# A change to a kernel

A Trainium2 kernel in Tile for eight cores. Each change is traced through the code before it is run; then its result is given, and at the end why.

## The inputs

From the reference program:

~~~python
kernel_name = 'mk_adaln_d1_jaxref_r4_1663d6'
~~~

The reference program's inputs, by name, type and shape, before any split over the cores:

~~~text
L0_attn_hidden_states: bfloat16 [2, 2048, 512]
L0_attn_in_proj_w: bfloat16 [2048, 512]
L0_attn_conv_w: bfloat16 [1024, 1, 4]
L0_attn_conv_b: bfloat16 [1024]
L0_attn_x_proj_w: bfloat16 [160, 1024]
L0_attn_dt_proj_w: bfloat16 [1024, 128]
L0_attn_dt_proj_b: bfloat16 [1024]
L0_attn_A_log: bfloat16 [1024, 16]
L0_attn_D: bfloat16 [1024]
L0_attn_out_proj_w: bfloat16 [512, 1024]
L0_ffn_factors: bfloat16 [8, 512, 512]
L0_ffn_bias: bfloat16 [512]
L0_c: bfloat16 [2, 512]
L0_wmod: bfloat16 [512, 3072]
~~~

## The kernel

This version passes the check below.

~~~python
from contextlib import ExitStack
import numpy as np
import concourse.bass as bass
from concourse import mybir
BF = mybir.dt.bfloat16
F32 = mybir.dt.float32
AF = mybir.ActivationFunctionType
ALU = mybir.AluOpType
GROUPS = [list(range(8))]
W8 = ("core_a", "core_b", "hbm")
P = 128
NST = 16
EPS = 1e-5
NCH = 4
TC = 512
H = 256
NG = NCH * NST
def input_shard_spec():
    return {
        "L0_attn_hidden_states": ("core_a", None, None),
        "L0_attn_x_proj_w": (None, W8),
        "L0_attn_dt_proj_w": (W8, None),
        "L0_attn_dt_proj_b": (W8,),
        "L0_attn_A_log": (W8, None),
        "L0_attn_D": (W8,),
        "L0_attn_out_proj_w": (None, W8),
        "L0_ffn_factors": (None, W8, None),
        "L0_wmod": (None, W8),
    }
def kernel(tc, ins, outs):
    nc = tc.nc
    x = ins["L0_attn_hidden_states"]
    out = outs[0]
    ident_dram = nc.inline_tensor(np.eye(P, dtype=np.float32), name="ident_f32")
    table_np = np.zeros((8, 4), np.float32)
    for r in range(8):
        table_np[r, r // 4] = 1.0
        table_np[r, 2] = 0.0 if r % 4 == 0 else 1.0
    table_dram = nc.inline_tensor(table_np, name="core_table")
    with ExitStack() as es:
        const = es.enter_context(tc.sbuf_pool(name="const", bufs=1))
        work = es.enter_context(tc.sbuf_pool(name="work", bufs=2))
        small = es.enter_context(tc.sbuf_pool(name="small", bufs=4))
        bcp = es.enter_context(tc.sbuf_pool(name="bcp", bufs=2))
        scp = es.enter_context(tc.sbuf_pool(name="scp", bufs=3))
        psm = es.enter_context(tc.psum_pool(name="psm", bufs=3))
        psb = es.enter_context(tc.psum_pool(name="psb", bufs=2))
        psy = es.enter_context(tc.psum_pool(name="psy", bufs=1))
        es.enter_context(tc.manual_schedule())
        open_colls = []
        ncoll = [0]
        def exchange(dst, src, **word):
            while open_colls:
                yield
            open_colls.append(1)
            ncoll[0] += 1
            with tc.collective(replica_groups=GROUPS, shared_outs=[dst], sems=1, stream=f"x{ncoll[0] % 4}") as cc:
                yield
                (recv,) = cc.sems
                inc = cc.remote_dma_broadcast_einops(dst, src, remote_sem=recv, **word)
                cc.wait_inc(recv, inc, acquire=[dst])
            open_colls.pop()
            yield
        def gather(dst, src, pat="R p f -> S p R f"):
            return exchange(dst, src, repeat=pat)
        def a2a(dst, src, pat="R p S f -> S p R f"):
            return exchange(dst, src, rearrange=pat)
        def run(g):
            for _ in g:
                pass
        zero1 = const.tile([P, 1], F32, name="zero1")
        nc.vector.memset(zero1[:], 0.0)
        warm = const.tile([P, 1], F32, name="warm")
        nc.scalar.activation(warm[:], zero1[:], AF.Silu)
        identf = const.tile([P, P], F32, name="identf")
        nc.scalar.dma_start(out=identf[:], in_=ident_dram[:, :])
        cmod = const.tile([8, P], BF, name="cmod")
        nc.scalar.dma_start(out=cmod[:], in_=ins["L0_c"][:, :].rearrange("b (k p) -> (b k) p", p=P))
        wmod = bcp.tile([P, 4, 384], BF, name="wmod", tag="Ct")
        nc.scalar.dma_start(out=wmod[:], in_=ins["L0_wmod"][:, :].rearrange("(k p) n -> p k n", p=P))
        pid = nc.sync.partition_id()
        q = pid % 4
        win = bcp.tile([P, 2, 512], BF, name="win", tag="Bt")
        xr = [const.tile([P, 512], BF, name=f"xr{c}") for c in range(NCH)]
        def load_x(c):
            for par in range(2):
                nc.sync.dma_start(
                    out=xr[c][par * 64:par * 64 + 64, :],
                    in_=x[0, bass.ds(q * P + c * TC, P), :].rearrange("(j two) h -> two j h", two=2)[par])
        nc.sync.dma_start(out=win[:, 0, :], in_=ins["L0_attn_in_proj_w"][bass.ds(pid * P, P), :])
        load_x(0)
        xh = const.tile([P, 512], BF, name="xh")
        nc.vector.memset(xh[:], 0.0)
        for c in range(NCH):
            o = (q * P + 2045) % 2048 if c == 0 else q * P + (c * TC - 3)
            nc.sync.dma_start(out=xh[32 * c:32 * c + 3, :], in_=x[0, bass.ds(o, 3), :])
        tab = const.tile([P, 4], F32, name="tab")
        nc.sync.dma_start(out=tab[:], in_=table_dram[bass.ds(pid, 1), :].rearrange("a b -> (a b)").partition_broadcast(P))
        nc.sync.dma_start(out=win[:, 1, :], in_=ins["L0_attn_in_proj_w"][bass.ds(pid * P + 1024, P), :])
        convw = const.tile([P, 8, 4], BF, name="convw")
        nc.scalar.dma_start(out=convw[:], in_=ins["L0_attn_conv_w"][:, :, :].rearrange("(k p) o t -> p k (o t)", p=P))
        convb = const.tile([8, P], BF, name="convb")
        nc.scalar.dma_start(out=convb[:], in_=ins["L0_attn_conv_b"][:].rearrange("(k p) -> k p", p=P))
        wxp0 = const.tile([P, P], BF, name="wxp0")
        nc.scalar.dma_start(out=wxp0[:], in_=ins["L0_attn_x_proj_w"][0:P, :])
        wxp1 = const.tile([32, P], BF, name="wxp1")
        nc.scalar.dma_start(out=wxp1[:], in_=ins["L0_attn_x_proj_w"][P:160, :])
        dtw = const.tile([P, P], BF, name="dtw")
        nc.sync.dma_start(out=dtw[:], in_=ins["L0_attn_dt_proj_w"][:, :])
        dtb = const.tile([P, 1], BF, name="dtb")
        nc.sync.dma_start(out=dtb[:], in_=ins["L0_attn_dt_proj_b"][:].rearrange("(p o) -> p o", o=1))
        alog = const.tile([P, NST], BF, name="alog")
        nc.sync.dma_start(out=alog[:], in_=ins["L0_attn_A_log"][:, :])
        dvec = const.tile([P, 1], BF, name="dvec")
        nc.sync.dma_start(out=dvec[:], in_=ins["L0_attn_D"][:].rearrange("(p o) -> p o", o=1))
        for c in range(1, NCH):
            load_x(c)
        wout = const.tile([P, 4, P], BF, name="wout")
        nc.sync.dma_start(out=wout[:], in_=ins["L0_attn_out_proj_w"][:, :].rearrange("(k p) e -> p k e", p=P))
        biasr = const.tile([1, 512], BF, name="biasr")
        nc.sync.dma_start(out=biasr[:], in_=ins["L0_ffn_bias"][:].rearrange("(o e) -> o e", o=1))
        epst = const.tile([P, 1], F32, name="epst")
        nc.gpsimd.memset(epst[:], EPS)
        nhalf = const.tile([P, 1], F32, name="nhalf")
        nc.gpsimd.memset(nhalf[:], -0.5)
        ident = const.tile([P, P], BF, name="ident")
        nc.vector.tensor_copy(ident[:], identf[:])
        ones = const.tile([P, P], F32, name="ones")
        onesb = const.tile([16, P], BF, name="onesb")
        S = [const.tile([P, 4, 2, H + 2], BF, name=f"S{g}") for g in range(4)]
        def ln_stats(src, rows, on_pool):
            st = small.tile([P, 6], F32, name="st")
            nc.vector.bn_stats(st[:rows], src)
            mvt = small.tile([P, 2], F32, name="mvt")
            nc.vector.bn_aggr(mvt[:rows], st[:rows])
            rs = small.tile([P, 1], F32, name="rs")
            if on_pool:
                ve = small.tile([P, 1], F32, name="ve")
                nc.gpsimd.tensor_tensor(out=ve[:rows], in0=mvt[:rows, 1:2], in1=epst[:rows], op=ALU.add)
                nc.gpsimd.tensor_tensor(out=rs[:rows], in0=ve[:rows], in1=nhalf[:rows], op=ALU.pow)
            else:
                lv = small.tile([P, 1], F32, name="ve")
                nc.scalar.activation(lv[:rows], mvt[:rows, 1:2], AF.Ln, bias=epst[:rows])
                nc.scalar.activation(rs[:rows], lv[:rows], AF.Exp, scale=-0.5)
            return mvt, rs
        def normalize(src, rows, dst, st):
            nc.vector.tensor_scalar(out=dst, in0=src, scalar1=st[0][:rows, 0:1], scalar2=st[1][:rows],
                                    op0=ALU.subtract, op1=ALU.mult)
        mods = const.tile([P, 6], F32, name="mods")
        modall = const.tile([P, 8, 6], F32, name="modall")
        gmod = gather(modall[:], mods[:])
        next(gmod)
        ctp = psm.tile([P, 8], BF, name="ctp", tag="mm")
        nc.tensor.transpose(ctp[:], cmod[:], ident[0:8, 0:8])
        csil = const.tile([P, 8], BF, name="csil")
        nc.scalar.activation(csil[:], ctp[:], AF.Silu)
        WT = [const.tile([P, 8, 512], BF, name=f"WT{a}") for a in range(2)]
        wt_my = [const.tile([P, 512], BF, name=f"wt_my{a}") for a in range(2)]
        def transpose_w(a):
            tp = psm.tile([P, 512], BF, name="tpw", tag="mm")
            for k in range(4):
                nc.tensor.transpose(tp[:, k * P:(k + 1) * P], win[:, a, k * P:(k + 1) * P], ident[:])
            return tp
        tp0 = transpose_w(0)
        modp = psm.tile([P, 3, 2], F32, name="modp", tag="mm")
        for j in range(3):
            for k in range(4):
                nc.tensor.matmul(modp[:, j, :], lhsT=wmod[:, k, j * P:(j + 1) * P],
                                 rhs=csil[:, k::4], start=(k == 0), stop=(k == 3))
        nc.vector.tensor_copy(wt_my[0][:], tp0[:])
        nc.vector.tensor_copy(mods[:], modp[:].rearrange("p j b -> p (j b)"))
        run(gmod)
        gW = gather(WT[0][:], wt_my[0][:])
        run(gW)
        xnA = work.tile([P, 1, 512], BF, name="xnA", tag="e1", bufs=1)
        st0 = ln_stats(xr[0][:], P, True)
        sth = ln_stats(xh[:], P, True)
        XPT = const.tile([P, 8, 160], BF, name="XPT")
        xp_my = const.tile([P, 160], BF, name="xp_my")
        gX = gather(XPT[:], xp_my[:])
        next(gX)
        normalize(xr[0][:], P, xnA[:, 0, :], st0)
        normalize(xh[:], P, xh[:], sth)
        xhn = xh
        cbp = psm.tile([P, 8], BF, name="cbp", tag="mm")
        nc.tensor.transpose(cbp[:], convb[:], ident[0:8, 0:8])
        cbt = const.tile([P, 8], F32, name="cbt")
        nc.vector.tensor_copy(cbt[:], cbp[:])
        convwf = const.tile([P, 32], F32, name="convwf")
        nc.vector.tensor_copy(convwf[:], convw[:].rearrange("p k t -> p (k t)"))
        tpx = psm.tile([P, 160], BF, name="tpx", tag="mm")
        nc.tensor.transpose(tpx[:, 0:P], wxp0[:], ident[:])
        nc.tensor.transpose(tpx[:, P:160], wxp1[:], ident[0:32, 0:32])
        nc.vector.tensor_copy(xp_my[:], tpx[:])
        run(gX)
        gG = gather(WT[1][:], wt_my[1][:])
        next(gG)
        tp1 = transpose_w(1)
        nc.scalar.activation(wt_my[1][:], tp1[:], AF.Copy)
        run(gG)
        for g in range(4):
            nc.gpsimd.memset(S[g][:, :, :, 0:1], 0.0)
        nc.gpsimd.memset(onesb[:], 1.0)
        nc.gpsimd.memset(ones[:], 1.0)
        cdiag = work.tile([P, 32, P], BF, name="cdiag", tag="OR", bufs=1)
        def conv_diag(i):
            if i % 8 < 4:
                nc.vector.tensor_scalar(out=cdiag[:, i, :], in0=ident[:], scalar1=convwf[:, i:i + 1], scalar2=None, op0=ALU.mult)
            else:
                nc.scalar.activation(cdiag[:, i, :], ident[:], AF.Copy, scale=convwf[:, i:i + 1])
        for i in range(16):
            conv_diag(i)
        mv3 = modall[:].rearrange("p r (j b) -> p (r j) b", b=2)
        mtmp = const.tile([P, 24], F32, name="mtmp")
        nc.vector.tensor_scalar(out=mtmp[:], in0=mv3[:, :, 0], scalar1=tab[:, 0:1], scalar2=None, op0=ALU.mult)
        m = const.tile([P, 24], F32, name="m")
        nc.vector.scalar_tensor_tensor(out=m[:], in0=mv3[:, :, 1], scalar=tab[:, 1:2], in1=mtmp[:], op0=ALU.mult, op1=ALU.add)
        ca1 = const.tile([P, 4], F32, name="ca1")
        nc.vector.tensor_scalar(out=ca1[:], in0=m[:, 4:8], scalar1=1.0, scalar2=None, op0=ALU.add)
        cb1 = const.tile([P, 4], F32, name="cb1")
        nc.vector.tensor_scalar(out=cb1[:], in0=m[:, 16:20], scalar1=1.0, scalar2=None, op0=ALU.add)
        sa, sb = m[:, 0:4], m[:, 12:16]
        w = P + 3
        hTs = {(0,): const.tile([P, 4, 1, w], BF, name="hT0"),
               (1,): const.tile([P, 4, 1, w], BF, name="hT1"),
               (2, 3): const.tile([P, 4, 2, w], BF, name="hT2")}
        th = psm.tile([P, 4, P], BF, name="th", tag="mm")
        tx = psm.tile([P, 4, P], BF, name="tx", tag="mm")
        for k in range(4):
            nc.tensor.transpose(tx[:, k, :], xnA[:, 0, k * P:(k + 1) * P], ident[:])
        for k in range(4):
            nc.tensor.transpose(th[:, k, :], xhn[:, k * P:(k + 1) * P], ident[:])
        thv = th[:].rearrange("p k (c f) -> p k c f", f=32)
        h0 = hTs[(0,)]
        for k in range(4):
            o_ = h0[:, k, 0, 3:w].rearrange("p (j two) -> p two j", two=2)
            i_ = tx[:, k, :].rearrange("p (two j) -> p two j", two=2)
            nc.vector.tensor_scalar(out=o_, in0=i_, scalar1=ca1[:, k:k + 1], scalar2=sa[:, k:k + 1], op0=ALU.mult, op1=ALU.add)
            nc.scalar.activation(h0[:, k, :, 0:3], thv[:, k, 0:1, 0:3], AF.Identity, scale=ca1[:, k:k + 1], bias=sa[:, k:k + 1])
        nc.vector.tensor_scalar(out=h0[:, :, 0, 0:3], in0=h0[:, :, 0, 0:3], scalar1=tab[:, 2:3], scalar2=None, op0=ALU.mult)
        UA, GA, DL, BC = [None] * NCH, [None] * NCH, [None] * NCH, [None] * NCH
        def deint(ap):
            return ap.rearrange("p t (j two) -> p t two j", two=2)
        def par_out(ap):
            return ap.rearrange("p t (two j) -> p t two j", two=2)
        def inproj(chs, e, ):
            nt = len(chs)
            pp = psm.tile([P, nt, w], F32, name="ph", tag="mm")
            for k in range(4):
                nc.tensor.matmul(pp[:], lhsT=WT[0][:, e, k * P:(k + 1) * P], rhs=hTs[chs][:, k, :, :], start=(k == 0), stop=(k == 3))
            return pp
        def evac_h(chs, e, pp, dve):
            hp = work.tile([P, len(chs), w], BF, name=f"hp{len(chs)}", bufs=3)
            if dve:
                nc.vector.tensor_copy(hp[:], pp[:])
            else:
                nc.scalar.activation(hp[:], pp[:], AF.Copy)
            return hp
        def conv(chs, e, hp, pool_, tag):
            pc = pool_.tile([P, len(chs), P], F32, name="pc", tag=tag)
            for t in range(4):
                nc.tensor.matmul(pc[:], lhsT=cdiag[:, e * 4 + t, :], rhs=hp[:, :, t:t + P], start=(t == 0), stop=(t == 3))
            return pc
        def evac_u(u, e, pc, silu):
            nc.scalar.activation(par_out(u[:, e]), deint(pc[:]), AF.Silu if silu else AF.Identity, bias=cbt[:, e:e + 1])
        def gate(chs, e):
            pp = psm.tile([P, len(chs), P], F32, name="pg", tag="mm")
            for k in range(4):
                nc.tensor.matmul(pp[:], lhsT=WT[1][:, e, k * P:(k + 1) * P], rhs=hTs[chs][:, k, :, 3:w], start=(k == 0), stop=(k == 3))
            return pp
        def evac_g(gt, e, pp, silu):
            nc.scalar.activation(par_out(gt[:, e]), deint(pp[:]), AF.Silu if silu else AF.Copy)
        def send_tile(nt, name):
            return work.tile([P, 8, nt, P], BF, name=name, tag="ugs", bufs=2)
        def recv_tile(nt, name):
            return const.tile([P, 8, nt, P], BF, name=name)
        def fl(t):
            return t[:].rearrange("p r t f -> p r (t f)")
        def xproj(chs, u):
            nt = len(chs)
            dl = work.tile([P, nt * P], BF, name="dl", bufs=1)
            bc = work.tile([32, nt * P], BF, name="bc", bufs=1)
            pd = psm.tile([P, nt, P], F32, name="pd", tag="mm")
            for e in range(8):
                nc.tensor.matmul(pd[:], lhsT=XPT[:, e, 0:P], rhs=u[:, e], start=(e == 0), stop=(e == 7))
            pb = psm.tile([32, nt, P], F32, name="pb", tag="mm")
            for e in range(8):
                nc.tensor.matmul(pb[:], lhsT=XPT[:, e, P:160], rhs=u[:, e], start=(e == 0), stop=(e == 7))
            yield
            nc.scalar.activation(dl[:], pd[:].rearrange("p t f -> p (t f)"), AF.Copy)
            nc.vector.tensor_copy(bc[:], pb[:].rearrange("p t f -> p (t f)"))
            yield dl, bc
        def send_dl_bc(chs, dl, bc):
            nt = len(chs)
            DLt = recv_tile(nt, f"DL{chs[0]}")
            yield from gather(fl(DLt), dl[:])
            BCd = nc.dram_tensor(f"BC{chs[0]}", [32, nt * 2, 8, 64], BF)
            yield from gather(BCd[:, :, :, :], bc[:].rearrange("p (t j) -> p t j", j=64), "R p t j -> S p t R j")
            for t, c in enumerate(chs):
                DL[c] = DLt[:, :, t, :]
                BC[c] = BCd[:, 2 * t:2 * t + 2, :, :].rearrange("n t r j -> n t (r j)")
        def send_u(chs, u):
            Ut = recv_tile(len(chs), f"U{chs[0]}")
            yield from a2a(fl(Ut), fl(u))
            for t, c in enumerate(chs):
                UA[c] = Ut[:, :, t, :]
        def send_g(chs, gt):
            Gt = recv_tile(len(chs), f"G{chs[0]}")
            yield from a2a(fl(Gt), fl(gt))
            for t, c in enumerate(chs):
                GA[c] = Gt[:, :, t, :]
        c0 = (0,)
        u0 = send_tile(1, "u0")
        pps, hps, pcs = {}, {}, {}
        pps[0] = inproj(c0, 0)
        for e in range(9):
            if e < 7:
                pps[e + 1] = inproj(c0, e + 1)
            if e < 8:
                hps[e] = evac_h(c0, e, pps.pop(e), e % 2 == 0)
                if e < 4:
                    for i in range(16 + 4 * e, 20 + 4 * e):
                        conv_diag(i)
                pcs[e] = conv(c0, e, hps.pop(e), psb, "pb2")
            if e > 0:
                evac_u(u0, e - 1, pcs.pop(e - 1), True)
        su = send_u(c0, u0)
        next(su)
        xg = xproj(c0, u0)
        next(xg)
        dl, bc = next(xg)
        run(su)
        run(send_dl_bc(c0, dl, bc))
        for k in range(4):
            nc.vector.tensor_scalar(out=hTs[(1,)][:, k, :, 0:3], in0=thv[:, k, 1:2, 0:3], scalar1=ca1[:, k:k + 1], scalar2=sa[:, k:k + 1], op0=ALU.mult, op1=ALU.add)
            nc.vector.tensor_scalar(out=hTs[(2, 3)][:, k, :, 0:3], in0=thv[:, k, 2:4, 0:3], scalar1=ca1[:, k:k + 1], scalar2=sa[:, k:k + 1], op0=ALU.mult, op1=ALU.add)
        g0 = send_tile(1, "g0")
        pgs = {}
        for e in range(9):
            if e < 8:
                pgs[e] = gate(c0, e)
            if e > 0:
                evac_g(g0, e - 1, pgs.pop(e - 1), True)
        run(send_g(c0, g0))
        aneg = const.tile([P, NST], F32, name="aneg")
        nc.scalar.activation(aneg[:], alog[:], AF.Exp)
        tp = psm.tile([P, P], BF, name="tpd", tag="mm")
        nc.tensor.transpose(tp[:], dtw[:], ident[:])
        dtwt = const.tile([P, P], BF, name="dtwt")
        nc.vector.tensor_copy(dtwt[:], tp[:])
        dtbf = const.tile([P, 1], F32, name="dtbf")
        nc.vector.tensor_copy(dtbf[:], dtb[:])
        dvf = const.tile([P, 1], F32, name="dvf")
        nc.vector.tensor_copy(dvf[:], dvec[:])
        ddiag = const.tile([P, P], BF, name="ddiag")
        nc.vector.tensor_scalar(out=ddiag[:], in0=ident[:], scalar1=dvf[:], scalar2=None, op0=ALU.mult)
        nc.vector.tensor_scalar(out=aneg[:], in0=aneg[:], scalar1=-1.0, scalar2=None, op0=ALU.mult)
        def pview(ap):
            return ap.rearrange("p r (t j) -> p t r j", t=2)
        chunk = [dict() for _ in range(NCH)]
        def prep(c):
            d = chunk[c]
            U = pview(UA[c])
            DLv = pview(DL[c])
            dt = work.tile([P, 2, TC], F32, name="dt")
            e1 = work.tile([P, 2, TC], F32, name="e1", bufs=1)
            pds = []
            for par in range(2):
                pd = psm.tile([P, TC], F32, name="pdt", tag="mm")
                nc.tensor.matmul(pd[:], lhsT=dtwt[:], rhs=DLv[:, par], start=True, stop=True)
                pds.append(pd)
            yield
            for par in range(2):
                nc.vector.tensor_scalar(out=e1[:, par, :], in0=pds[par][:], scalar1=dtbf[:], scalar2=30.0, op0=ALU.add, op1=ALU.min)
            for par in range(2):
                nc.scalar.activation(e1[:, par, :], e1[:, par, :], AF.Exp)
                nc.scalar.activation(e1[:, par, :], e1[:, par, :], AF.Ln, bias=1.0)
            yield
            for par in range(2):
                nc.vector.scalar_tensor_tensor(out=dt[:, par, :], in0=pds[par][:], scalar=dtbf[:], in1=e1[:, par, :], op0=ALU.add, op1=ALU.max)
            dts = work.tile([P, TC], F32, name="dts")
            nc.vector.tensor_tensor(out=dts[:], in0=dt[:, 0, :], in1=dt[:, 1, :], op=ALU.add)
            dtu = work.tile([P, 2, TC], BF, name="dtu")
            nc.vector.tensor_tensor(out=dtu[:].rearrange("p t (r j) -> p t r j", j=64), in0=dt[:].rearrange("p t (r j) -> p t r j", j=64), in1=U, op=ALU.mult)
            d.update(dt=dt, dts=dts, dtu=dtu, U=U)
            yield
        def prep_q0(c):
            d = chunk[c]
            bs = small.tile([16, TC], BF, name="bs", bufs=1)
            nc.sync.dma_start(out=bs[:], in_=BC[c][0:16, 0, :])
            cs = small.tile([16, TC], BF, name="cs", bufs=1)
            nc.sync.dma_start(out=cs[:], in_=BC[c][16:32, 0, :])
            yield
            bcm = small.tile([16, TC], BF, name="bcm", bufs=1)
            nc.vector.tensor_tensor(out=bcm[:], in0=bs[:], in1=cs[:], op=ALU.mult)
            pq = psm.tile([P, TC], F32, name="pq", tag="mm")
            nc.tensor.matmul(pq[:], lhsT=onesb[:], rhs=bcm[:], start=True, stop=True)
            yield
            q0 = work.tile([P, TC], BF, name="q0")
            nc.vector.tensor_tensor(out=q0[:], in0=pq[:], in1=d["dtu"][:, 0, :], op=ALU.mult)
            d["q0"] = q0
            yield
        def front(chs, gchs):
            nt = len(chs)
            sts = []
            for c in chs:
                sts.append(ln_stats(xr[c][:], P, True))
            yield
            xn = work.tile([P, nt, 512], BF, name="xn", tag="e1", bufs=1)
            for t, c in enumerate(chs):
                normalize(xr[c][:], P, xn[:, t, :], sts[t])
            yield
            hT = hTs[chs]
            prev = None
            for k in range(5):
                cur = None
                if k < 4:
                    cur = psm.tile([P, nt, P], BF, name="tph", tag="mm")
                    for t in range(nt):
                        nc.tensor.transpose(cur[:, t, :], xn[:, t, k * P:(k + 1) * P], ident[:])
                if k > 0:
                    for t in range(nt):
                        o_ = hT[:, k - 1, t, 3:w].rearrange("p (j two) -> p two j", two=2)
                        i_ = prev[:, t, :].rearrange("p (two j) -> p two j", two=2)
                        nc.scalar.activation(o_, i_, AF.Identity, scale=ca1[:, k - 1:k], bias=sa[:, k - 1:k])
                prev = cur
                yield
            u = send_tile(nt, f"u{chs[0]}")
            pps, hps, pcs = {}, {}, {}
            for e in range(10):
                if 1 <= e <= 8:
                    hps[e - 1] = evac_h(chs, e - 1, pps.pop(e - 1), False)
                if e >= 2:
                    pcs[e - 2] = conv(chs, e - 2, hps.pop(e - 2), psm, "mm")
                if e < 8:
                    pps[e] = inproj(chs, e)
                if e >= 3:
                    evac_u(u, e - 3, pcs.pop(e - 3), False)
                yield
            evac_u(u, 7, pcs.pop(7), False)
            gt = None
            if gchs:
                gt = send_tile(len(gchs), f"g{gchs[0]}")
                yield from gate_raw(gchs, gt)
            f = u[:].rearrange("p e t f -> p (e t f)")
            nc.scalar.activation(f, f, AF.Silu)
            if gt is not None:
                f = gt[:].rearrange("p e t f -> p (e t f)")
                nc.scalar.activation(f, f, AF.Silu)
            yield
            su = send_u(chs, u)
            next(su)
            xg = xproj(chs, u)
            next(xg)
            yield
            dl, bc = next(xg)
            yield from su
            yield from send_dl_bc(chs, dl, bc)
            if gt is not None:
                yield from send_g(gchs, gt)
        def gate_raw(gchs, gt):
            prev = None
            for e in range(9):
                cur = gate(gchs, e) if e < 8 else None
                if e > 0:
                    evac_g(gt, e - 1, prev, False)
                prev = cur
                yield
        def gates(gchs):
            gt = send_tile(len(gchs), f"g{gchs[0]}")
            yield from gate_raw(gchs, gt)
            f = gt[:].rearrange("p e t f -> p (e t f)")
            nc.scalar.activation(f, f, AF.Silu)
            yield
            yield from send_g(gchs, gt)
        wts = {}
        def out_prep():
            tp = psm.tile([P, 512], BF, name="tpo", tag="mm")
            for k in range(4):
                nc.tensor.transpose(tp[:, k * P:(k + 1) * P], wout[:, k, :], ident[:])
            yield
            wo_my = work.tile([P, 512], BF, name="wo_my", bufs=1)
            nc.scalar.activation(wo_my[:], tp[:], AF.Copy)
            WOF = const.tile([P, 12, 512], BF, name="WOF")
            WO, WF = WOF[:, 0:8], WOF[:, 8:12]
            yield from gather(WO, wo_my[:])
            wts.update(WO=WO, WF=WF)
            def gate_row(nm, i0):
                sg = const.tile([P, 4], F32, name=nm + "s")
                nc.vector.tensor_scalar(out=sg[:], in0=m[:, i0:i0 + 4], scalar1=0.0, scalar2=2.0, op0=ALU.is_ge, op1=ALU.mult)
                ab = const.tile([P, 4], F32, name=nm + "a")
                nc.scalar.activation(ab[:], m[:, i0:i0 + 4], AF.Abs)
                nc.vector.tensor_scalar(out=ab[:], in0=ab[:], scalar1=0.25, scalar2=None, op0=ALU.max)
                gv = const.tile([P, 4], F32, name=nm + "v")
                nc.vector.scalar_tensor_tensor(out=gv[:], in0=sg[:], scalar=-1.0, in1=ab[:], op0=ALU.add, op1=ALU.mult)
                yield
                rp = psm.tile([P, 512], F32, name="rp", tag="mm")
                for k in range(4):
                    dg = work.tile([P, P], F32, name="dg")
                    nc.scalar.activation(dg[:], identf[:], AF.Copy, scale=gv[:, k:k + 1])
                    nc.tensor.matmul(rp[:, k * P:(k + 1) * P], lhsT=ones[:], rhs=dg[:], start=True, stop=True)
                yield
                row = work.tile([P, 512], BF, name=nm + "row", bufs=1)
                nc.scalar.activation(row[:], rp[:], AF.Copy)
                yield row
            for row in gate_row("ga", 8):
                yield
            for e in range(8):
                nc.vector.tensor_tensor(out=WO[:, e, :], in0=WO[:, e, :], in1=row[:], op=ALU.mult)
                yield
            fac = work.tile([64, 8, 512], BF, name="fac", tag="OR", bufs=1)
            nc.sync.dma_start(out=fac[:], in_=ins["L0_ffn_factors"][:, :, :].rearrange("r p e -> p r e"))
            for row in gate_row("gb", 20):
                yield
            pf = psm.tile([64, 512], F32, name="pf", tag="mm")
            for r in range(8):
                nc.tensor.matmul(pf[:], lhsT=ident[0:64, 0:64], rhs=fac[:, r, :], start=(r == 0), stop=(r == 7))
            yield
            wf_my = work.tile([64, 512], BF, name="wf_my", bufs=1)
            nc.scalar.activation(wf_my[:], pf[:], AF.Copy, scale=float(8 ** -0.5))
            WFd = nc.dram_tensor("WFd", [8, 64, 512], BF)
            yield from gather(WFd[:, :, :], wf_my[:], "R p f -> S R p f")
            yield
            nc.sync.dma_start(out=WF, in_=WFd[:, :, :].rearrange("(k t) p e -> (t p) k e", t=2))
            yield
            br = const.tile([1, 512], BF, name="br")
            nc.vector.tensor_tensor(out=br[:], in0=biasr[:], in1=row[0:1, :], op=ALU.mult)
            for k in range(4):
                nc.vector.tensor_tensor(out=WF[:, k, :], in0=WF[:, k, :], in1=row[:], op=ALU.mult)
                yield
            wts.update(br=br)
        def out_phase(c):
            ys = chunk[c]["ys"]
            YR = work.tile([P, 8, P], BF, name="YR")
            yield from a2a(YR[:], ys[:])
            yield
            po = psm.tile([P, 512], F32, name="po", tag="po", bufs=1)
            nc.tensor.matmul(po[:], lhsT=ident[:], rhs=xr[c][:], start=True, stop=False)
            for e in range(8):
                nc.tensor.matmul(po[:], lhsT=YR[:, e, :], rhs=wts["WO"][:, e, :], start=False, stop=(e == 7))
            yield
            mvt, rs = ln_stats(po[:], P, False)
            nm = small.tile([P, 1], F32, name="nm")
            nc.vector.scalar_tensor_tensor(out=nm[:], in0=mvt[:, 0:1], scalar=-1.0, in1=rs[:], op0=ALU.mult, op1=ALU.mult)
            yield
            xn2 = work.tile([P, 512], BF, name="xn2")
            nc.scalar.activation(xn2[:], po[:], AF.Identity, scale=rs[:], bias=nm[:])
            yield
            h2 = work.tile([P, 4, P], BF, name="h2")
            tp = psm.tile([P, 4, P], BF, name="tp2", tag="mm")
            for k in range(4):
                nc.tensor.transpose(tp[:, k, :], xn2[:, k * P:(k + 1) * P], ident[:])
            yield
            for k in range(4):
                nc.scalar.activation(h2[:, k, :], tp[:, k, :], AF.Identity, scale=cb1[:, k:k + 1], bias=sb[:, k:k + 1])
            yield
            nc.tensor.matmul(po[:], lhsT=onesb[0:1, :], rhs=wts["br"][:], start=False, stop=False, skip_group_check=True)
            for k in range(4):
                nc.tensor.matmul(po[:], lhsT=h2[:, k, :], rhs=wts["WF"][:, k, :], start=False, stop=(k == 3), skip_group_check=True)
            yield
            ot = work.tile([P, 512], BF, name="ot")
            nc.scalar.activation(ot[:], po[:], AF.Copy)
            OR = work.tile([P, 8, 512], BF, name="OR", tag="OR", bufs=1)
            yield from gather(OR[:], ot[:])
            yield
            for b in range(2):
                for par in range(2):
                    nc.sync.dma_start(
                        out=out[b, c * TC:(c + 1) * TC, :].rearrange("(q j two) h -> two j q h", q=4, two=2)[par],
                        in_=OR[par * 64:par * 64 + 64, 4 * b:4 * b + 4, :])
            yield
        run(prep(0))
        run(prep_q0(0))
        Bts, Cts, As, Bs, Zs, yps = {}, {}, {}, {}, {}, {}
        def load_b(k):
            if 2 * k < NG:
                c, n = divmod(2 * k, NST)
                Bts[k] = bcp.tile([P, 2, 2, TC], BF, name="Bt", tag="Bt")
                nc.sync.dma_start(out=Bts[k][:], in_=BC[c][n:n + 2].partition_broadcast(P))
        def load_c(k):
            if 2 * k < NG:
                c, n = divmod(2 * k, NST)
                Cts[k] = bcp.tile([P, 2, 2, TC], BF, name="Ct", tag="Ct")
                nc.sync.dma_start(out=Cts[k][:], in_=BC[c][16 + n:18 + n].partition_broadcast(P))
        def exps(g):
            if g >= NG:
                return
            c, n = divmod(g, NST)
            d = chunk[c]
            a01 = scp.tile([P, 2, TC], BF, name="a01", bufs=4)
            nc.scalar.activation(a01[:], d["dt"][:], AF.Exp, scale=aneg[:, n:n + 1])
            a2 = scp.tile([P, TC], F32, name="a2")
            nc.scalar.activation(a2[:], d["dts"][:], AF.Exp, scale=aneg[:, n:n + 1])
            As[g] = (a01, a2)
        def inputs(g):
            if g >= NG:
                return
            c, n = divmod(g, NST)
            d = chunk[c]
            b = scp.tile([P, 2, TC], BF, name="b")
            nc.vector.tensor_tensor(out=b[:], in0=d["dtu"][:], in1=Bts[g // 2][:, g % 2], op=ALU.mult)
            pr = scp.tile([P, TC], BF, name="pr")
            nc.vector.tensor_tensor(out=pr[:], in0=As[g][0][:, 1, :], in1=b[:, 0, :], op=ALU.mult)
            pb2 = psb.tile([P, TC], F32, name="pb2")
            nc.tensor.matmul(pb2[:], lhsT=ident[:], rhs=b[:, 1, :], start=True, stop=False)
            nc.tensor.matmul(pb2[:], lhsT=ident[:], rhs=pr[:], start=False, stop=True)
            Bs[g] = pb2
        def scan(g):
            c, n = divmod(g, NST)
            s = S[n // 4]
            a01, a2 = As.pop(g)
            pb2 = Bs.pop(g)
            for bb in range(2):
                sl = slice(bb * H, (bb + 1) * H)
                nc.vector.tensor_tensor_scan(out=s[:, n % 4, bb, 1:H + 1], data0=a2[:, sl], data1=pb2[:, sl],
                                             initial=s[:, n % 4, bb, 0:1], op0=ALU.mult, op1=ALU.add)
            w_ = scp.tile([P, 2, H], BF, name="w")
            nc.vector.tensor_tensor(out=w_[:], in0=a01[:, 0, :].rearrange("p (b h) -> p b h", b=2), in1=s[:, n % 4, :, 0:H], op=ALU.mult)
            z = scp.tile([P, 2, TC], BF, name="z", bufs=4)
            Ct = Cts[g // 2]
            nc.gpsimd.tensor_tensor(out=z[:, 1, :].rearrange("p (b h) -> p b h", b=2), in0=s[:, n % 4, :, 1:H + 1],
                                    in1=Ct[:, g % 2, 1, :].rearrange("p (b h) -> p b h", b=2), op=ALU.mult)
            nc.gpsimd.tensor_tensor(out=z[:, 0, :], in0=w_[:].rearrange("p b h -> p (b h)"), in1=Ct[:, g % 2, 0, :], op=ALU.mult)
            if n % 4 == 3 and c < NCH - 1:
                nc.gpsimd.tensor_copy(s[:, :, :, 0:1], s[:, :, :, H:H + 1])
            Zs[g] = z
        def accumulate(g):
            if g < 0 or g >= NG:
                return
            c, n = divmod(g, NST)
            d = chunk[c]
            if n == 0:
                yps[c] = psy.tile([P, 2, TC], F32, name="yp")
                for par in range(2):
                    nc.tensor.matmul(yps[c][:, par, :], lhsT=ddiag[:], rhs=d["U"][:, par], start=True, stop=False)
                nc.tensor.matmul(yps[c][:, 0, :], lhsT=ident[:], rhs=d["q0"][:], start=False, stop=False)
            z = Zs.pop(g)
            for par in (1, 0):
                nc.tensor.matmul(yps[c][:, par, :], lhsT=ident[:], rhs=z[:, par, :], start=False, stop=(n == NST - 1))
        def finish_y(c):
            ys = work.tile([P, 8, P], BF, name="ys")
            nc.vector.tensor_tensor(out=pview(ys[:]), in0=yps[c][:].rearrange("p t (r j) -> p t r j", j=64), in1=pview(GA[c]), op=ALU.mult)
            chunk[c]["ys"] = ys
        LAG = 3
        tasks = []
        TASKS = [
            (0, 3, lambda: front((1,), ())),
            (12, 2, lambda: prep(1)),
            (14, 1, lambda: prep_q0(1)),
            (13, 3, lambda: front((2, 3), (1,))),
            (16, 2, out_prep),
            (30, 1, lambda: out_phase(0)),
            (28, 2, lambda: prep(2)),
            (30, 1, lambda: prep_q0(2)),
            (31, 1, lambda: gates((2, 3))),
            (42, 1, lambda: out_phase(1)),
            (43, 1, lambda: prep(3)),
            (46, 1, lambda: prep_q0(3)),
            (55, 2, lambda: out_phase(2)),
        ]
        load_b(0)
        load_c(0)
        load_b(1)
        load_c(1)
        exps(0)
        exps(1)
        inputs(0)
        for g in range(NG):
            for start, rate, make in TASKS:
                if start == g:
                    tasks.append((rate, make()))
            exps(g + 2)
            inputs(g + 1)
            if g % 2 == 0:
                load_b(g // 2 + 2)
            scan(g)
            if g % 2 == 1:
                load_c(g // 2 + 2)
            accumulate(g - LAG)
            if g % NST == LAG - 1 and g > NST:
                finish_y(g // NST - 1)
            for t in list(tasks):
                for _ in range(t[0]):
                    if next(t[1], "end") == "end":
                        tasks.remove(t)
                        break
        for t in tasks:
            run(t[1])
        for g in range(NG - LAG, NG):
            accumulate(g)
        finish_y(NCH - 1)
        run(out_phase(NCH - 1))
~~~

## The check

Each version is built for the chip and then run in the instruction-level simulator with its race detector on. The run must end, and the outputs must be finite and agree with the reference within bounds. A version can fail by a data race, a semaphore race, a deadlock, NaN or inf, wrong values, a read of memory that it has not written, or a refusal by the build. The simulator fills memory that was never written with NaN and refuses most reads of bytes that still belong to an earlier tile. Tile gives a tile its slot at its first write; tiles of one tag take their slots in the order in which the code first writes them, while other ready work may be reordered; a deadlock over slots is found when the kernel is built.

## Change 1, to the kernel above

~~~diff
--- before.py
+++ after.py
@@ -72,14 +72,14 @@
         nc.vector.memset(zero1[:], 0.0)
         warm = const.tile([P, 1], F32, name="warm")
         nc.scalar.activation(warm[:], zero1[:], AF.Silu)
+        pid = nc.sync.partition_id()
+        q = pid % 4
         identf = const.tile([P, P], F32, name="identf")
         nc.scalar.dma_start(out=identf[:], in_=ident_dram[:, :])
         cmod = const.tile([8, P], BF, name="cmod")
         nc.scalar.dma_start(out=cmod[:], in_=ins["L0_c"][:, :].rearrange("b (k p) -> (b k) p", p=P))
         wmod = bcp.tile([P, 4, 384], BF, name="wmod", tag="Ct")
         nc.scalar.dma_start(out=wmod[:], in_=ins["L0_wmod"][:, :].rearrange("(k p) n -> p k n", p=P))
-        pid = nc.sync.partition_id()
-        q = pid % 4
         win = bcp.tile([P, 2, 512], BF, name="win", tag="Bt")
         xr = [const.tile([P, 512], BF, name=f"xr{c}") for c in range(NCH)]
         def load_x(c):
@@ -91,20 +91,21 @@
         load_x(0)
         xh = const.tile([P, 512], BF, name="xh")
         nc.vector.memset(xh[:], 0.0)
-        for c in range(NCH):
-            o = (q * P + 2045) % 2048 if c == 0 else q * P + (c * TC - 3)
-            nc.sync.dma_start(out=xh[32 * c:32 * c + 3, :], in_=x[0, bass.ds(o, 3), :])
+        x4 = x[0].rearrange("(c t) h -> c t h", c=NCH)
+        t0 = (q * P + 509) % 512
+        nc.sync.dma_start(out=xh[0:3, :], in_=x4[0, bass.ds(t0, 3), :])
+        nc.sync.dma_start(out=xh[3:12, :], in_=x4[bass.ds((q + 3) // 4, 3), bass.ds(t0, 3), :])
         tab = const.tile([P, 4], F32, name="tab")
         nc.sync.dma_start(out=tab[:], in_=table_dram[bass.ds(pid, 1), :].rearrange("a b -> (a b)").partition_broadcast(P))
         nc.sync.dma_start(out=win[:, 1, :], in_=ins["L0_attn_in_proj_w"][bass.ds(pid * P + 1024, P), :])
         convw = const.tile([P, 8, 4], BF, name="convw")
-        nc.scalar.dma_start(out=convw[:], in_=ins["L0_attn_conv_w"][:, :, :].rearrange("(k p) o t -> p k (o t)", p=P))
+        nc.sync.dma_start(out=convw[:], in_=ins["L0_attn_conv_w"][:, :, :].rearrange("(k p) o t -> p k (o t)", p=P))
         convb = const.tile([8, P], BF, name="convb")
-        nc.scalar.dma_start(out=convb[:], in_=ins["L0_attn_conv_b"][:].rearrange("(k p) -> k p", p=P))
+        nc.sync.dma_start(out=convb[:], in_=ins["L0_attn_conv_b"][:].rearrange("(k p) -> k p", p=P))
         wxp0 = const.tile([P, P], BF, name="wxp0")
-        nc.scalar.dma_start(out=wxp0[:], in_=ins["L0_attn_x_proj_w"][0:P, :])
+        nc.sync.dma_start(out=wxp0[:], in_=ins["L0_attn_x_proj_w"][0:P, :])
         wxp1 = const.tile([32, P], BF, name="wxp1")
-        nc.scalar.dma_start(out=wxp1[:], in_=ins["L0_attn_x_proj_w"][P:160, :])
+        nc.sync.dma_start(out=wxp1[:], in_=ins["L0_attn_x_proj_w"][P:160, :])
         dtw = const.tile([P, P], BF, name="dtw")
         nc.sync.dma_start(out=dtw[:], in_=ins["L0_attn_dt_proj_w"][:, :])
         dtb = const.tile([P, 1], BF, name="dtb")
@@ -230,7 +231,7 @@
             nc.tensor.transpose(tx[:, k, :], xnA[:, 0, k * P:(k + 1) * P], ident[:])
         for k in range(4):
             nc.tensor.transpose(th[:, k, :], xhn[:, k * P:(k + 1) * P], ident[:])
-        thv = th[:].rearrange("p k (c f) -> p k c f", f=32)
+        thv = th[:, :, 0:12].rearrange("p k (c f) -> p k c f", f=3)
         h0 = hTs[(0,)]
         for k in range(4):
             o_ = h0[:, k, 0, 3:w].rearrange("p (j two) -> p two j", two=2)
@@ -371,13 +372,16 @@
                 pds.append(pd)
             yield
             for par in range(2):
-                nc.vector.tensor_scalar(out=e1[:, par, :], in0=pds[par][:], scalar1=dtbf[:], scalar2=30.0, op0=ALU.add, op1=ALU.min)
-            for par in range(2):
-                nc.scalar.activation(e1[:, par, :], e1[:, par, :], AF.Exp)
-                nc.scalar.activation(e1[:, par, :], e1[:, par, :], AF.Ln, bias=1.0)
-            yield
-            for par in range(2):
-                nc.vector.scalar_tensor_tensor(out=dt[:, par, :], in0=pds[par][:], scalar=dtbf[:], in1=e1[:, par, :], op0=ALU.add, op1=ALU.max)
+                nc.scalar.activation(e1[:, par, :], pds[par][:], AF.Abs, bias=dtbf[:])
+                if c > 0:
+                    nc.scalar.activation(dt[:, par, :], pds[par][:], AF.Relu, bias=dtbf[:])
+                else:
+                    nc.vector.tensor_scalar(out=dt[:, par, :], in0=pds[par][:], scalar1=dtbf[:], scalar2=0.0, op0=ALU.add, op1=ALU.max)
+            nc.scalar.activation(e1[:], e1[:], AF.Exp, scale=-1.0)
+            nc.scalar.activation(e1[:], e1[:], AF.Ln, bias=1.0)
+            yield
+            yield
+            nc.vector.tensor_tensor(out=dt[:], in0=dt[:], in1=e1[:], op=ALU.add)
             dts = work.tile([P, TC], F32, name="dts")
             nc.vector.tensor_tensor(out=dts[:], in0=dt[:, 0, :], in1=dt[:, 1, :], op=ALU.add)
             dtu = work.tile([P, 2, TC], BF, name="dtu")
@@ -406,7 +410,7 @@
             for c in chs:
                 sts.append(ln_stats(xr[c][:], P, True))
             yield
-            xn = work.tile([P, nt, 512], BF, name="xn", tag="e1", bufs=1)
+            xn = work.tile([P, nt, 512], BF, name="xn", bufs=1)
             for t, c in enumerate(chs):
                 normalize(xr[c][:], P, xn[:, t, :], sts[t])
             yield
@@ -506,7 +510,7 @@
             for row in gate_row("ga", 8):
                 yield
             for e in range(8):
-                nc.vector.tensor_tensor(out=WO[:, e, :], in0=WO[:, e, :], in1=row[:], op=ALU.mult)
+                nc.gpsimd.tensor_tensor(out=WO[:, e, :], in0=WO[:, e, :], in1=row[:], op=ALU.mult)
                 yield
             fac = work.tile([64, 8, 512], BF, name="fac", tag="OR", bufs=1)
             nc.sync.dma_start(out=fac[:], in_=ins["L0_ffn_factors"][:, :, :].rearrange("r p e -> p r e"))
@@ -526,7 +530,7 @@
             br = const.tile([1, 512], BF, name="br")
             nc.vector.tensor_tensor(out=br[:], in0=biasr[:], in1=row[0:1, :], op=ALU.mult)
             for k in range(4):
-                nc.vector.tensor_tensor(out=WF[:, k, :], in0=WF[:, k, :], in1=row[:], op=ALU.mult)
+                nc.gpsimd.tensor_tensor(out=WF[:, k, :], in0=WF[:, k, :], in1=row[:], op=ALU.mult)
                 yield
             wts.update(br=br)
         def out_phase(c):
@@ -539,7 +543,8 @@
             for e in range(8):
                 nc.tensor.matmul(po[:], lhsT=YR[:, e, :], rhs=wts["WO"][:, e, :], start=False, stop=(e == 7))
             yield
-            mvt, rs = ln_stats(po[:], P, False)
+            mvt, rs = ln_stats(po[:], P, True)
+            yield
             nm = small.tile([P, 1], F32, name="nm")
             nc.vector.scalar_tensor_tensor(out=nm[:], in0=mvt[:, 0:1], scalar=-1.0, in1=rs[:], op0=ALU.mult, op1=ALU.mult)
             yield
@@ -592,14 +597,18 @@
             a2 = scp.tile([P, TC], F32, name="a2")
             nc.scalar.activation(a2[:], d["dts"][:], AF.Exp, scale=aneg[:, n:n + 1])
             As[g] = (a01, a2)
-        def inputs(g):
+        def input_b(g):
             if g >= NG:
                 return
             c, n = divmod(g, NST)
-            d = chunk[c]
             b = scp.tile([P, 2, TC], BF, name="b")
-            nc.vector.tensor_tensor(out=b[:], in0=d["dtu"][:], in1=Bts[g // 2][:, g % 2], op=ALU.mult)
-            pr = scp.tile([P, TC], BF, name="pr")
+            nc.vector.tensor_tensor(out=b[:], in0=chunk[c]["dtu"][:], in1=Bts[g // 2][:, g % 2], op=ALU.mult)
+            Bs[g] = b
+        def input_p(g):
+            if g >= NG:
+                return
+            b = Bs[g]
+            pr = scp.tile([P, TC], BF, name="pr", bufs=2)
             nc.vector.tensor_tensor(out=pr[:], in0=As[g][0][:, 1, :], in1=b[:, 0, :], op=ALU.mult)
             pb2 = psb.tile([P, TC], F32, name="pb2")
             nc.tensor.matmul(pb2[:], lhsT=ident[:], rhs=b[:, 1, :], start=True, stop=False)
@@ -608,18 +617,22 @@
         def scan(g):
             c, n = divmod(g, NST)
             s = S[n // 4]
-            a01, a2 = As.pop(g)
+            a2 = As[g][1]
             pb2 = Bs.pop(g)
             for bb in range(2):
                 sl = slice(bb * H, (bb + 1) * H)
                 nc.vector.tensor_tensor_scan(out=s[:, n % 4, bb, 1:H + 1], data0=a2[:, sl], data1=pb2[:, sl],
                                              initial=s[:, n % 4, bb, 0:1], op0=ALU.mult, op1=ALU.add)
-            w_ = scp.tile([P, 2, H], BF, name="w")
-            nc.vector.tensor_tensor(out=w_[:], in0=a01[:, 0, :].rearrange("p (b h) -> p b h", b=2), in1=s[:, n % 4, :, 0:H], op=ALU.mult)
+        def outputs(g):
+            c, n = divmod(g, NST)
+            s = S[n // 4]
+            a01 = As.pop(g)[0]
             z = scp.tile([P, 2, TC], BF, name="z", bufs=4)
             Ct = Cts[g // 2]
             nc.gpsimd.tensor_tensor(out=z[:, 1, :].rearrange("p (b h) -> p b h", b=2), in0=s[:, n % 4, :, 1:H + 1],
                                     in1=Ct[:, g % 2, 1, :].rearrange("p (b h) -> p b h", b=2), op=ALU.mult)
+            w_ = scp.tile([P, 2, H], BF, name="w")
+            nc.vector.tensor_tensor(out=w_[:], in0=a01[:, 0, :].rearrange("p (b h) -> p b h", b=2), in1=s[:, n % 4, :, 0:H], op=ALU.mult)
             nc.gpsimd.tensor_tensor(out=z[:, 0, :], in0=w_[:].rearrange("p b h -> p (b h)"), in1=Ct[:, g % 2, 0, :], op=ALU.mult)
             if n % 4 == 3 and c < NCH - 1:
                 nc.gpsimd.tensor_copy(s[:, :, :, 0:1], s[:, :, :, H:H + 1])
@@ -645,18 +658,18 @@
         tasks = []
         TASKS = [
             (0, 3, lambda: front((1,), ())),
-            (12, 2, lambda: prep(1)),
-            (14, 1, lambda: prep_q0(1)),
+            (10, 1, lambda: prep(1)),
+            (13, 1, lambda: prep_q0(1)),
             (13, 3, lambda: front((2, 3), (1,))),
             (16, 2, out_prep),
-            (30, 1, lambda: out_phase(0)),
-            (28, 2, lambda: prep(2)),
+            (26, 1, lambda: prep(2)),
+            (28, 1, lambda: out_phase(0)),
             (30, 1, lambda: prep_q0(2)),
             (31, 1, lambda: gates((2, 3))),
-            (42, 1, lambda: out_phase(1)),
-            (43, 1, lambda: prep(3)),
+            (41, 1, lambda: out_phase(1)),
+            (42, 1, lambda: prep(3)),
             (46, 1, lambda: prep_q0(3)),
-            (55, 2, lambda: out_phase(2)),
+            (51, 1, lambda: out_phase(2)),
         ]
         load_b(0)
         load_c(0)
@@ -664,16 +677,19 @@
         load_c(1)
         exps(0)
         exps(1)
-        inputs(0)
+        input_b(0)
+        input_p(0)
         for g in range(NG):
             for start, rate, make in TASKS:
                 if start == g:
                     tasks.append((rate, make()))
             exps(g + 2)
-            inputs(g + 1)
+            input_b(g + 1)
             if g % 2 == 0:
                 load_b(g // 2 + 2)
             scan(g)
+            input_p(g + 1)
+            outputs(g)
             if g % 2 == 1:
                 load_c(g // 2 + 2)
             accumulate(g - LAG)
~~~

### Trace

1. The diff, in order.
- `pid` and `q` move above the first loads.
- Four three-row loads of `xh` become two, into `xh[0:3]` and `xh[3:12]`; `thv` becomes `th[:, :, 0:12]` with f=3.
- `convw`, `convb`, `wxp0` and `wxp1` move to the sync queue.
- `prep` computes softplus as relu plus ln(1+exp(-|x|)), writes `dt` earlier, and gains a yield.
- `xn` leaves tag `e1`.
- The `WO` and `WF` scalings go to gpsimd.
- `out_phase` takes its statistics through the pool path, with one more yield.
- `inputs` splits into `input_b` and `input_p`, `scan` into `scan` and `outputs`; `pr` drops to 2 slots.
- Task starts and rates change.

2. Does the new `xh` load fetch the same rows? `t0=(q*P+509)%512` is 509, 125, 253, 381 for q=0..3.
- q=0: `(q+3)//4`=0 gives chunks 0..2 at 509, so rows 509, 1021, 1533, which equal c*512-3.
- q=1: the index is 1, so chunks 1..3 at 125 give 637, 1149, 1661, which equal 128+c*512-3. q=3 also gives 1, and 1+3=4 stays in bounds, as does 509+3=512.
- Slot 0 for q=0 holds rows 509..511 instead of 2045..2047, but `h0[:, :, 0, 0:3]` is multiplied by `tab[:, 2:3]`, which is 0 there.

Partition 3c+f matches the new `thv`. Rows 12..127 keep the memset zeros, so the whole transpose is finite.

3. Is that DMA legal in form? Destination is [9,512], source [3,3,512]. Element counts and order agree, and the destination steps partitions through dim 0 only. Whether the builder wants equal ranks is not printed. This remains a small risk.

4. Softplus: max(x,0)+ln(1+exp(-|x|)) equals the old function. `bias=dtbf[:]` is a [P,1] F32 operand, and PSUM may be read by both engines. With c=0, ScalarE (`Abs`) and VectorE (`tensor_scalar`) read the same `pds` bank with no data edge. Could they collide? The Trainium skill's PSUM page says even two reads of one bank and quadrant collide, but Tile orders any same-bank pair of two engines within a tensor, so these are serialized. `e1` and `dt` are written fully before the joint Exp and the add.

5. Is `chunk[c]` filled in time? `front((1,))` takes 1+1+5+10+1+1+1+4=24 yields at 3 per trip, so it ends at g=8. `prep(1)` reads `UA[1]` and `DL[1]` at g=10, and its fourth resume, g=13, does `d.update`. `exps(16)` is at g=14.

`front((2,3),(1,))` has 35 yields from g=13 and ends at g=24. `prep(2)` runs g=26..29; `exps(32)` is at g=30. `prep(3)` runs g=42..45; `exps(48)` is at g=46. Each is one trip ahead. `prep_q0(1)` reads `dtu` at g=15, after g=13.

6. Old readers of `dt`, `dts` and `dtu` (2 slots): `prep(2)` writes `dt` at g=27, and chunk 0's last `exps` was at g=13. `prep(3)` writes at g=43, and chunk 1's last `input_b(31)` was at g=30. No overlap.

7. PSUM tag `mm`, 3 slots. `prep` holds two tiles for one trip. At g=10, 26 and 42 no other live `mm` tile crosses: `front` ends at 8 and 24, `gates` allocates its last at g=38, and `out_prep` past g=25 allocates none. At g=14 `pq` plus `front`'s `prev` and `cur` make 3, then `prev` is evacuated. At g=35 `tp2`, `gates` `prev` and `cur` make 3, and `prev` is evacuated at once. The limit is met, never passed. Banks: 3+1+2+2=8, unchanged.

8. Collectives and `out_phase`. `out_phase(0)` starts at g=28, uses `WO` at g=31 (scaled by g=22) and `br` at g=37 (set at g=29). `gates` opens its exchange at g=41, so `out_phase(1)` yields in `while open_colls` and opens at g=42. `out_phase(2)` opens at g=51, after `finish_y(2)` at g=50. `out_phase(1)` reaches its `OR` gather at g=52, finds it open, and opens at g=53. `po` has one slot: `ot` of phase 1 reads it at g=52, phase 2 writes at g=54. `OR` of phase 1 is stored at g=56, phase 2 gathers at g=61. After g=63 only phase 2 remains, its gather popped at g=62, so `run` cannot spin.

9. The scan split. Before the loop, `input_b(0)` then `input_p(0)` leaves `Bs[0]=pb2`. Trip 0: `Bs[1]=b`, `scan(0)` pops `pb2`, `input_p(1)` reads `b` and stores `pb2`, `outputs(0)` pops `As[0]`. Trip 30: `input_b(31)` reads `Bts[15]` before `load_b(17)` takes its slot; trip 31: `outputs(31)` reads `Cts[15]` before `load_c(17)`. Trip 63: both input calls return at 64. `As[g]` survives `scan`, since only `outputs` pops it. Live counts: `a01` 3 of 4, `b` 2 of 3, `pr` 2 of 2, `z` 4 of 4. `pb2` for g+1 is written after the scan of g is emitted. The carry copy of `s` column 0 still follows `w_`'s read of columns 0:H.

10. Pool operands: `WO`, `WF` and `row` are SBUF bf16, legal on GpSimd. In `ln_stats(po, P, True)` only VectorE's `bn_stats` reads PSUM; gpsimd reads `mvt`, `epst` and `nhalf`. The pow path already serves other statistics.

11. Space, in bytes per partition, padded to 32: const 91744; work 63936 (now with `xn` 2048); small 3712; bcp 16384; scp 33792. The sum is 209568 against about 208 KiB, which leaves about 3,200. The net change is +1024. It fits on the printed tiles; any staging inside collectives is not shown.

12. Weighing: no fault survives. The riskiest new access is the rank-mismatched `xh[3:12, :]` load; its addresses are right by `bass.ds((q + 3) // 4, 3)`, and only builder acceptance is open, with tight space behind it. The forecast is that the version passes.

Verdict before the run: it passes the check (chance of passing: 82 in 100).

### Result

The version passed the check.

## Why change 1 passed

A near version deadlocked:

~~~text
concourse.bass_interp.DeadlockException: Deadlock detected!
Tile xn_1086 (needed by I-1087, InstTensorScalarPtr from kernel.py::148) is waiting for a slot of tag 'e1' of pool 'work' (bufs=1); all of that tag's slots are held by e1_1014.
Tile Ct_1110 (needed by I-1111, InstDMACopy from kernel.py::589) is waiting for a slot of tag 'Ct' (without tag= or offset=, a tile's tag is its name) of pool 'bcp' (bufs=2); all of that tag's slots are held by Ct_1038, Ct_987.
If the tiles on a line above must be live at the same time, raise bufs= for their tag or give some of them another tag.
[cut]
~~~

From that version to this one:

~~~diff
--- before.py
+++ after.py
@@ -411,5 +411,5 @@
                 sts.append(ln_stats(xr[c][:], P, True))
             yield
-            xn = work.tile([P, nt, 512], BF, name="xn", tag="e1", bufs=1)
+            xn = work.tile([P, nt, 512], BF, name="xn", bufs=1)
             for t, c in enumerate(chs):
                 normalize(xr[c][:], P, xn[:, t, :], sts[t])
@@ -661,5 +661,5 @@
             (10, 1, lambda: prep(1)),
             (13, 1, lambda: prep_q0(1)),
-            (12, 3, lambda: front((2, 3), (1,))),
+            (13, 3, lambda: front((2, 3), (1,))),
             (16, 2, out_prep),
             (26, 1, lambda: prep(2)),
~~~

The weak place is `e1` in `prep(1)`, a `bufs=1` tile. At rate 1 from g=10, the tile is written at g=11, g=12 is the bare second `yield`, and its last read, `nc.vector.tensor_tensor(out=dt[:], in0=dt[:], in1=e1[:], op=ALU.add)`, comes at g=13.

In the near version `front((2, 3), (1,))` started at g=12 and wrote `xn` on its second resume of that trip, still under tag `e1`. So the VectorE write of `xn` waited for the only slot ahead of the VectorE read that frees it. The message says this: `xn_1086` waits for tag 'e1', "held by e1_1014". The second line, `Ct_1110` behind `Ct_1038` and `Ct_987`, is likely downstream: the loads at g=9 and g=11 hold both slots, and their readers need VectorE work queued behind the blocked normalize. The message does not name that link.

Here `xn = work.tile([P, nt, 512], BF, name="xn", bufs=1)` has its own slot, and start 13 also puts `prep(1)`, earlier in `tasks`, ahead of `front`. Either edit alone would likely do; not run. The kernel before the change shared the tag safely: `prep(1)` at (12, 2) made its last read of `e1` in trip 13, before `front` wrote `xn`.

On a chip. No chip run of this version is shown, and a pass in the simulator leaves that open.

The trace in hindsight. The forecast was right, but no step tested the `xn`/`e1` lifetime. Step 1 notes "`xn` leaves tag `e1`" and step 11 only charges its 2048 bytes; step 5 came closest, placing `prep(1)`'s fourth resume at g=13.

Step 9 is false in "`b` 2 of 3, `pr` 2 of 2": `input_p(g)` is emitted a trip before `input_b(g+1)`, so by the count that gives `a01` 3 and `z` 4, each has one live tile.

The recount confirms the other figures: 24 and 35 yields, ends at g=8 and g=24, `WO` at g=22, `br` at g=29, and 209568 bytes with about 3,200 left. The pass settles step 3's doubt about builder acceptance and step 11's about unseen staging.

To carry over. When a task's rate or an added `yield` stretches the life of a `bufs=1` tile, list every other tile of its tag and check, trip by trip in task order, that none is first written before the old tile's last read.
